# A change to a kernel

A Trainium2 kernel in raw Bass. Each change is traced through the code before it is run; then its result is given, and at the end why.

## The kernel

This version passes the check below. Parts that the changes do not touch are left out, as marked.

~~~python
from contextlib import ExitStack
import numpy as np
import concourse.bass as bass
from concourse import mybir
ALU = mybir.AluOpType
ACT = mybir.ActivationFunctionType
AX = mybir.AxisListType
F32 = mybir.dt.float32
BF16 = mybir.dt.bfloat16
F16 = mybir.dt.float16
P = 128
SLOTS = 8
IMGS = 8
L = 64
TILES = 4
TOK = IMGS * L
# ... lines 17 to 25 left out
FF = 1024
NF = FF // P
# ... lines 28 to 36 left out
def build(nc, x, tokW, tokb, wqkv, bqk, bv, rW1, rb1, rW2, rb2, gateW, eb, w1, w3, w2, s1, s3, s2,
          wat, wpr, wup, wdn, ident, par, sel, delta, rev64, cmask, ridx, iota64, rev8, out):
    with ExitStack() as ctx:
# ... lines 40 to 43 left out
        PS = ctx.enter_context(nc.psum_tensor("PS", [P, 8, 512], F32))
# ... lines 45 to 57 left out
        wup_s = sb("wup_s", [P, C, FF]); wdn_s = sb("wdn_s", [P, NF, E])
# ... lines 59 to 69 left out
        work = sb("work", [P, NF, TOK])
# ... lines 71 to 76 left out
        xT1 = sb("xT1", [P, C, TOK + L]); xT2 = sb("xT2", [P, C, TOK])
        qT = sb("qT", [P, C, TOK]); kM = sb("kM", [P, C, 2, TOK])
        vbuf = sb("vbuf", [P, TILES * HP * 2 * 2 * VW])
        Vb = vbuf[:, :].rearrange("p (j hp e v) -> p j hp e v", j=IMGS, hp=HP, e=2)
        V2 = vbuf[:, 0:TILES * NH * 2 * HD].rearrange("p (t h m) -> p t h m", t=TILES, h=NH)
        V2q = vbuf[:, 0:TILES * NH * 2 * HD].rearrange("p (x q d) -> p x q d", q=4, d=HD)
        h1T = sb("h1T", [P, TOK // 2])
        t1 = sb("t1", [P, L]); sg1 = sb("sg1", [P, L]); t2 = sb("t2", [P, L]); sg2 = sb("sg2", [P, L])
        wk = [sb(f"wk{i}", [P, L]) for i in range(3)]
        m8 = [sb(f"m8_{i}", [P, 8]) for i in range(5)]
        cand = sb("cand", [P, L]); selk = sb("selk", [P, L]); keep = sb("keep", [P, L]); bias = sb("bias", [P, L])
        mb = sb("mb", [P, 4, L], BF16)
        mx = sb("mx", [P, 2, NH])
        Pm = sb("Pm", [P, 2, NH * L]); PT = sb("PT", [P, 2, HP, P])
        rden = sb("rden", [P, NH]); yn = sb("yn", [P, E])
        th = sb("th", [P, C * TOK]); u = sb("u", [P, C * TOK]); hs = sb("hs", [P, C * TOK])
        sabs = sb("sabs", [P, 2]); thr = sb("thr", [P, 2]); nthr = sb("nthr", [P, 2])
        vr = sb("vr", [P, 2, TILES]); rq = sb("rq", [P, 2, TILES]); pq = sb("pq", [P, 2, TILES])
        rr = sb("rr", [P, TILES]); r4 = sb("r4", [P, TILES])
        msq = sb("msq", [P, TILES]); rg = sb("rg", [P, TILES])
        rge = sb("rge", [P, TILES]); rgi = sb("rgi", [P, TILES])
        lg = sb("lg", [P, SLOTS * TILES, NX])
        NT = SLOTS * TILES
        CH = 2 * NT
        RB = CH // 4
        flat = wup_s[:, :, :].rearrange("p c n -> p (c n)")
        rs = {n: flat[:, k * NT * NX:(k + 1) * NT * NX]
              for k, n in enumerate(("ex", "pr", "s", "m", "a", "b", "oh1", "oh2"))}
        r3 = {n: v[:, :].rearrange("p (t e) -> p t e", e=NX) for n, v in rs.items()}
        rsm = {n: sb("rv_" + n, [P, NT]) for n in ("mx", "sum", "inv", "m1", "c1", "m2", "c2")}
        gs, wins, gk, gd = (wdn_s[:, :, :].rearrange("p f n -> p (f n)")[:, k * NT * 4:(k + 1) * NT * 4]
                            .rearrange("p (t g) -> p t g", g=4) for k in range(4))
        cmp = sb("cmp", [P, NT])
        wt = sb("wt", [P, CH]); ei = sb("ei", [P, 2 * NT]); gg = sb("gg", [P, 2 * NT])
        code = sb("code", [P, CH + RB])
        cnt = sb("cnt", [P, NX]); off = sb("off", [P, NX])
        AC = [sb("AT", [P, 64]), sb("CT", [P, 64])]
        tabA = sb("tabA", [64, 2, HID], F16)
        one_hot = s1_h[:, :, :, :].rearrange("p k c n -> p (k c n)").rearrange("p (k e) -> p k e", k=RB)
        one_hot_T = w1_s[0:64, :, :, :].rearrange("p e c h -> p (e c h)")[:, NH * L:2 * NH * L].bitcast(F16)
        wz = wup_s[:, :, :].rearrange("p c n -> p (c n)")
        tz = wdn_s[:, :, :].rearrange("p f n -> p (f n)")
        one_hot_w = tz[:, 0:RB * 64].rearrange("p (k e) -> p k e", k=RB)
# ... lines 120 to 126 stand in the diff
        spare = work[:, 0:NF, :].rearrange("p (n k) t -> p n (k t)", n=2)
        wup_f = wup_s[:, :, :].rearrange("p c n -> p (c n)")
        wdn_f = wdn_s[:, :, :].rearrange("p f n -> p (f n)")
        half_q = wqkv_h[:, :, :, :].rearrange("p h c n -> p (h c n)")[:, 0:C * FF]
        half_t = tokW_h[:, :, :, :].rearrange("p h k n -> p (h k n)")[:, 0:NF * E]
        wup_t, wdn_t = half_q, half_t
        wup_h = half_q.rearrange("p (c n) -> p c n", c=C)
        wdn_h = half_t.rearrange("p (f n) -> p f n", f=NF)
        w2_f = w2_s[:, :, :].rearrange("p e n -> p (e n)")
        raw, splits, at = [], [], 0
        for area, group in ((w2_f, ((tokW_h, tokW),)), (wup_f, ((wqkv_h, wqkv),)),
                            (wdn_f, ((s1_h, s1), (s3_h, s3), (s2_h, s2), (rW1_h, rW1), (gateW_h, gateW))),
                            (w2_f, ((wat_h, wat),))):
            at = 0
            for dst, src in group:
                n = src.shape[1] * src.shape[2]
                raw.append((area[:, at:at + n].rearrange("p (c n) -> p c n", c=src.shape[1]), src))
                splits.append((raw[-1][0], dst[:, 0, :, :], dst[:, 1, :, :]))
                at += n
        splits = [splits[n] for n in (0, 1, 5, 6, 2, 3, 4, 7)]
        PARTS = 3
        part_k = [slice(p * KP // PARTS, (p + 1) * KP // PARTS) for p in range(PARTS)]
        p_hi, p_lo = (w[:, :, :, :].rearrange("p e c h -> p (e c h)")[:, 0:KP * TOK // 2].bitcast(F16)
                      .rearrange("p (k n) -> p k n", k=KP) for w in (w1_s, w3_s))
        x1b = xT1[:, :, :].bitcast(F16)
        x1_hi, x1_lo = x1b[:, :, 0:TOK + L], x1b[:, :, TOK + L:2 * (TOK + L)]
        thb = th[:, :].bitcast(F16).rearrange("p (c k n) -> p c k n", c=C, k=2)
        hs_hi, hs_lo = thb[:, :, 0, :], thb[:, :, 1, :]
        x8 = sb("x8", [P, C, NX])
        kT, qM = qT, kM
        F = Pm
        relu_s = (th, hs)
        lin = (u, late)
        diag = PT[:, 0, 0, 0:64]
        diag_out = PT[:, 1, 0:TILES, 0:64]
        Gb = work[:, :, :].bitcast(F16)
        G_hi, G_lo = Gb[:, :, 0:TOK], Gb[:, :, TOK:2 * TOK]
        G_both = Gb.rearrange("p f (k n) -> p f k n", k=2)
# ... lines 165 to 175 stand in the diff
        Bk_out, Bq_mm, Bq_out, Bs_mm, Bv_mm, Bv_out = sems("Bk_out Bq_mm Bq_out Bs_mm Bv_mm Bv_out")
        diag_ok, quad_ok = sems("diag_ok quad_ok")
        cnt_mm, cnt_ok, dn_mm, embed_mm, embed_out, f0_ok = sems("cnt_mm cnt_ok dn_mm embed_mm embed_out f0_ok")
        f2_ok, g_ok, gate_mm, gex_ok, gh_out, gl_ok = sems("f2_ok g_ok gate_mm gex_ok gh_out gl_ok")
        gl_out, gT_mm, gT_ok, h1_mm, h1_out, h2_ok, quadv_ok = sems("gl_out gT_mm gT_ok h1_mm h1_out h2_ok quadv_ok")
        h3_ok, h4_ok, h5_ok, high_w, hs_ok, hs_split, k_mm = sems("h3_ok h4_ok h5_ok high_w hs_ok hs_split k_mm")
        k_out, keep_ok, lg_ok, lin_ok, loaded_A, loaded_B = sems("k_out keep_ok lg_ok lin_ok loaded_A loaded_B")
        hs_high, linv_ok = sem("hs_high"), sem("linv_ok")
        loaded_embed, loaded_experts, loaded_wat, low_w = sems("loaded_embed loaded_experts loaded_wat low_w")
        mb_ok, msq_ok, oh_ok, ohT_mm, ohT_ok, nm3_ok = sems("mb_ok msq_ok oh_ok ohT_mm ohT_ok nm3_ok")
        p_exp, p_hi_ok, p_lo_ok, p_sub, patch_in, pr_mm = sems("p_exp p_hi_ok p_lo_ok p_sub patch_in pr_mm")
        pt_mm, pt_out, pv_mm, q_mm, q_out = sems("pt_mm pt_out pv_mm q_mm q_out")
        r4_step, r8_mm, r8_ok, racc_ok, rden_ok = sems("r4_step r8_mm r8_ok racc_ok rden_ok")
        relu_ok, rg_ok, rg_step, rl_mm, routed_step = sems("relu_ok rg_ok rg_step rl_mm routed_step")
        routed_zero, rsg1, rstd1_ok, rstd2_ok, rstd3_ok = sems("routed_zero rsg1 rstd1_ok rstd2_ok rstd3_ok")
        rstd4_ok, rt1, rt2, s_mm, selk_ok, setup_b = sems("rstd4_ok rt1 rt2 s_mm selk_ok setup_b")
        setup_v, sh_mm, weighted_ok = sems("setup_v sh_mm weighted_ok")
        silu_step, smax, ss_mm, stored = sems("silu_step smax ss_mm stored")
        tab_lo_ok, tab_mm, tab_ok, tab_t, tabT_ok, th_neg = sems("tab_lo_ok tab_mm tab_ok tab_t tabT_ok th_neg")
        th_ok, th_set, thr_ok, top_step, tz_ok, u_ok = sems("th_ok th_set thr_ok top_step tz_ok u_ok")
        up_mm, V2_zero, v_mm, v_out, ve1_mv, ve1_ok = sems("up_mm V2_zero v_mm v_out ve1_mv ve1_ok")
        ve1_st, ve2_mv, ve2_ok, ve2_st, ve3_mv, ve3_ok = sems("ve1_st ve2_mv ve2_ok ve2_st ve3_mv ve3_ok")
        ve3_st, ve4_mv, ve4_ok, ve4_st, wz_ok, x3T_a = sems("ve3_st ve4_mv ve4_ok ve4_st wz_ok x3T_a")
        x3T_mm, x3T_v, x4T_a, x4T_mm, x4T_v, x8_ok, xn1_ok = sems("x3T_mm x3T_v x4T_a x4T_mm x4T_v x8_ok xn1_ok")
        xn2_ok, xn3_ok, xn4_ok, xT1_a, xT1_mm, xT1_v = sems("xn2_ok xn3_ok xn4_ok xT1_a xT1_mm xT1_v")
        xT1_w, xT2_a, xT2_mm, xT2_v, Y_mm, y_out = sems("xT1_w xT2_a xT2_mm xT2_v Y_mm y_out")
        yT_out, z_mm = sems("yT_out z_mm")
        loaded_S, sel_ok = sem("loaded_S"), sem("sel_ok")
        part_in = [sem(f"part_in{p}") for p in range(PARTS)]
        v_bias = sem("v_bias")
        def first(g):
            return isinstance(g, int) and g == 0
        def in_reg(eng, value):
            return value if isinstance(value, int) else eng.to_reg(value)
        steps = {}
        def after(chain, n=1):
            steps[chain] = steps.get(chain, 0) + n
            return steps[chain]
        loads_embed = [(ident_s, ident), (tokb_s, tokb)]
        loads_A = [raw[1], (bqk_s, bqk), (par_s, par), (rb1_s[0:64, :], rb1), (rb1_s[64:P, :], rb1), (rW2c[0:64, :], rW2),
# ... lines 216 to 261 left out
        def _(pe):
            PASSES = ((0, 0), (1, 0), (0, 1))
            def rows_product(dst, halves_, rows, w, cols, chunks):
                for n, ((wi, xi), k) in enumerate((pa, k) for pa in PASSES for k in range(chunks)):
# ... lines 266 to 275 left out
            def embed_first():
                def part(p, t, passes):
# ... lines 278 to 284 left out
                for p in range(PARTS):
                    pe.wait_ge(high_w, p + 1)
                    pe.wait_ge(p_hi_ok, p + 1)
                    for t in range(TILES):
                        part(p, t, PASSES[0:1])
                    pe.wait_ge(low_w, p + 1)
                    pe.wait_ge(p_lo_ok, p + 1)
                    for t in range(TILES):
                        m = part(p, t, PASSES[1:])
# ... lines 294 to 304 left out
            def proj_T(bank, w, col, x, done, cols=P):
                for n, ((wi, xi), c) in enumerate((pa, c) for pa in PASSES for c in range(C)):
                    m = pe.matmul(PS[0:cols, bank, :], w[:, wi, c, col:col + cols], x[xi][:, c, 0:TOK],
                                  start=(n == 0), stop=(n == 3 * C - 1))
                m.then_inc(done, 1)
            def two_T(outs_, x, hi_sem, lo_sem, g):
                for c in range(C):
                    for wi, xi in PASSES:
                        if wi == 0:
                            pe.wait_ge((hi_sem, lo_sem)[xi], 2 * g + c + 1)
                        for bank, w, col, done in outs_:
                            m = pe.matmul(PS[:, bank, :], w[:, wi, c, col:col + P], x[xi][:, c, 0:TOK],
# ... lines 317 to 319 left out
            def A2(g, turn=lambda: None):
                if not first(g):
                    pe.wait_ge(y_out, TILES * g)
                two_T([(6 + o, wqkv_h, o * P, q_mm) for o in range(C)], (x1_hi, x1_lo), xT1_a, xT1_v, g)
                for n, ((wi, xi), c) in enumerate((pa, c) for pa in PASSES for c in range(C)):
                    for half in range(2):
                        m = pe.matmul(PS[half * 64:(half + 1) * 64, 4, 0:TOK // 2], rW1_h[:, wi, c, :],
                                      (x1_hi, x1_lo)[xi][:, c, half * TOK // 2:(half + 1) * TOK // 2],
# ... lines 328 to 340 left out
                if first(g):
# ... lines 342 to 347 left out
            def image_values(j):
                halves_ = (x1_hi, x1_lo)
                for n, ((wi, xi), c) in enumerate((pa, c) for pa in PASSES for c in range(C)):
# ... lines 351 to 404 left out
            def attend_first(g, nxt):
# ... lines 406 to 411 left out
                if nxt:
# ... lines 413 to 418 left out
                if nxt:
# ... lines 420 to 490 left out
            def routed_tables():
                pe.wait_ge(loaded_experts, 16 * len(loads_experts))
                pe.wait_ge(x8_ok, 2)
                for n, w in enumerate((w1_s, w3_s)):
# ... lines 495 to 521 left out
            def routed_gates(g):
                pe.wait_ge(racc_ok, g)
                pe.wait_ge(ohT_ok, g)
                for k in range(RB):
                    for part in range(2):
                        m = pe.matmul(PS[:, (2, 3, 0, 1)[k // 4], (k % 4) * P:(k % 4 + 1) * P],
                                      one_hot_T[:, k * P:(k + 1) * P], tabA[:, part, :],
                                      start=(part == 0), stop=(part == 1))
# ... lines 530 to 539 left out
            def B1_qk(g, before):
                pe.wait_ge(x3T_a, 2 * g + 2)
                pe.wait_ge(x3T_v, 2 * g + 2)
                for c in range(C):
                    if not first(g) and c == 1:
                        pe.wait_ge(h4_ok, 2 * g - 1)
                    proj_T(4 + c, wat_h, E + c * P, (x1_hi, x1_lo), Bk_mm)
                for c in range(C):
                    if before:
                        pe.wait_ge(h5_ok, TILES * (g - 2) + 2 * c + 2)
                    elif not first(g) and c == 0:
                        pe.wait_ge(h4_ok, 1)
                    proj_T(7 - c, wat_h, c * P, (x1_hi, x1_lo), Bq_mm)
            def B1_v(g, tiles):
                for t in tiles:
                    if t == 0:
                        pe.wait_ge(Bq_out, 4 * g + 2)
                    elif t == 2:
# ... lines 558 to 560 left out
            def B2_scores(g, t):
                if t == 0:
                    pe.wait_ge(Bk_out, 2 * g + 2)
                    pe.wait_ge(Bq_out, 4 * g + 4)
                elif t == 2:
                    pe.wait_ge(lin_ok, 3 * g + 1)
                    pe.wait_ge(linv_ok, g + 1)
                hb = (t % 2) * 256
                for upper in (True, False):
                    qs = slice(0, L) if upper else slice(0, 32)
                    at = slice(0, L) if upper else slice(L, 96)
                    for b in range(2):
                        for i in range(4):
                            r = slice(32 * i, 32 * i + 32)
                            masked = PS[b * L:(b + 1) * L, i, hb:hb + 256].rearrange("p (h q) -> p h q", q=L)
                            pe.matmul(masked[:, :, qs], keyb[r, int(upper), :], cmaskb[r, :, at], start=upper,
                                      stop=False, tile_position=(32 * i, b * L), skip_group_check=True)
                image_scores(t, kT, qM, hb).then_inc(Bs_mm, 1)
            def B2_values(g, pair):
                for t in (2 * pair, 2 * pair + 1):
                    count = in_reg(pe, TILES * g + t + 1)
                    pe.wait_ge(setup_v, 1)
                    pe.wait_ge(f2_ok, count)
                    for c in range(C):
                        for e in range(2):
                            for b in range(2):
                                for i in range(4):
                                    rows = slice(b * L, (b + 1) * L)
                                    at = i * E + c * P + e * L
                                    to = (t % 2) * P + c * L
                                    m = pe.matmul(PS[32 * i:32 * i + 32, 4 + b, to:to + L],
                                                  V2[rows, t, 4 * i + 2 * c + e, :], F[rows, t % 2, at:at + L],
                                                  start=(e == 0), stop=(e == 1), tile_position=(b * L, 32 * i),
                                                  skip_group_check=True)
                    m.then_inc(Y_mm, 1)
            def B2_proj(g, pair, bank):
                pe.wait_ge(yT_out, 2 * g + pair + 1)
                for t in (2 * pair, 2 * pair + 1):
                    for c in range(C):
                        m = pe.matmul(PS[:, bank, (t % 2) * E:(t % 2 + 1) * E], yT[:, t, c, :],
                                      wpr_s[:, c, :], start=(c == 0), stop=(c == C - 1))
                m.then_inc(pr_mm, 1)
            def B3_up(g, nxt):
                pe.wait_ge(x4T_a, 2 * g + 2)
                pe.wait_ge(x4T_v, 2 * g + 2)
# ... lines 606 to 619 stand in the diff
                        m = pe.matmul(PS[32 * i:32 * i + 32, 6, t * 64:(t + 1) * 64], G_hi[:, f, at:at + 32],
                                      G_both[:, f, :, at:at + 32], start=(f == 0 and t == 0), stop=(f == NF - 1),
                                      tile_position=(0, 32 * i), skip_group_check=True)
                if f == NF - 1:
                    m.then_inc(ss_mm, 1)
            def B3_down(g, tiles):
                for t in tiles:
                    if t == 2:
                        pe.wait_ge(msq_ok, TILES * g + TILES)
                    for k, (part, f) in enumerate((part, f) for part in (G_hi, G_lo) for f in range(NF)):
                        m = pe.matmul(PS[:, 7 - t // 2, (t % 2) * E:(t % 2 + 1) * E],
                                      part[:, f, t * P:(t + 1) * P], wdn_h[:, f, :],
# ... lines 632 to 639 stand in the diff
                            m = pe.matmul(PS[:, t, 0:E], part[:, f, t * P:(t + 1) * P], wdn_h[:, f, :],
                                          start=(f == 0 and part is G_hi), stop=(f == NF - 1 and part is G_lo))
                        if f == NF - 1:
                            m.then_inc(dn_mm, 1)
            def slot_B(g, prev, nxt, routed=None):
                B2_scores(g, 2)
                if not prev:
# ... lines 647 to 653 stand in the diff
                else:
                    pe.wait_ge(Bv_out, 2 * g + 2)
                    pe.wait_ge(tab_ok, 1)
                    pe.wait_ge(tabT_ok, 2)
                    pe.wait_ge(tab_lo_ok, 1)
                    pe.wait_ge(racc_ok, 1)
                B2_values(g, 0)
                if nxt:
                    pe.wait_ge(lin_ok, 3 * g + 3)
                    for c in range(C):
                        transpose_chunk(g + 1, c, xn1, X3_BANKS[c], xn3_ok, x3T_mm)
                B2_proj(g, 0, 5)
                if prev:
                    B3_down(g - 1, (2, 3))
                if routed in ("first", "batch"):
                    routed_turn(g)
                if nxt:
                    B1_qk(g + 1, prev)
                if routed in ("batch", "last"):
                    routed_sums(g)
                if nxt:
                    pe.wait_ge(Bk_out, 2 * g + 4)
                else:
                    pe.wait_ge(h4_ok, 2 * g + 1)
                B2_values(g, 1)
                if nxt:
                    B1_v(g + 1, (0,))
                B2_proj(g, 1, 4)
                if routed in ("first", "batch"):
                    routed_gates(g)
                elif routed:
                    routed_out()
                if nxt:
                    B1_v(g + 1, range(1, TILES))
                    pe.wait_ge(Bv_out, 2 * g + 3)
                else:
                    pe.wait_ge(h5_ok, TILES * g)
                transpose_in(g, xn2, 6, xn4_ok, x4T_mm)
                if nxt:
                    if routed in ("first", "batch"):
                        pe.wait_ge(wz_ok, 2 * g)
                    elif routed:
# ... lines 696 to 698 left out
                B3_up(g, nxt)
# ... lines 700 to 719 left out
            slot_B(1, True, True, routed="first")
# ... lines 721 to 727 left out
        def _(act):
            def a_A2(g, patches=lambda: None, last_x4=lambda: None):
                for c in range(C):
                    act.wait_ge(xT1_mm, 2 * g + c + 1)
                    act.activation(x1_hi[:, c, 0:TOK], PS[:, 5 - c, :], ACT.Copy).then_inc(xT1_a, 1)
# ... lines 733 to 738 left out
                act.activation(h1T[:, :], PS[:, 4, 0:TOK // 2], ACT.Relu, bias=rb1_s[:, :], scale=1 / WS).then_inc(h1_out, 1)
                keys(g, 0)
                if first(g):
# ... lines 742 to 748 left out
                for n in range(2):
                    act.wait_ge(v_mm, 8 * g + 4 * n + 4)
                    for e in range(2):
                        r = slice(e * L, (e + 1) * L)
                        act.activation(Vb[r, 4 * n:4 * n + 4, :, e, 0:HD],
                                       PS[r, 2 + n, :].rearrange("p (j hp d) -> p j hp d", j=4, d=HD), ACT.Copy)\
# ... lines 755 to 765 left out
            def turns(g, pair):
                for t in (2 * pair, 2 * pair + 1):
                    for half in range(2):
                        act.wait_ge(pt_mm, 2 * (TILES * g + t) + half + 1)
                        act.activation(PT[:, t % 2, 4 * half:4 * half + 4, :], PS[:, TURN_BANKS[t][half], :],
                                       ACT.Copy)\
                           .then_inc(pt_out, 1)
            def x4_high(g):
                for c in range(C):
                    act.wait_ge(xT2_mm, 2 * g + c + 1)
                    act.activation(x4_hi[:, c, :], PS[:, 6 + c, :], ACT.Copy).then_inc(xT2_a, 1)
            def a_A4(g):
                for c in range(C):
                    act.wait_ge(a_mm, 2 * g + c + 1)
                    act.activation(th[:, c * TOK:(c + 1) * TOK], PS[:, (5, 7)[c], :], ACT.Tanh, scale=0.5 / WS)\
                       .then_inc(th_ok, 1)
                for c in range(C):
                    act.wait_ge(hs_ok, 2 * g + c + 1)
                    act.activation(hs_hi[:, c, :], hs[:, c * TOK:(c + 1) * TOK], ACT.Copy).then_inc(hs_high, 1)
            def high_weights(n0, n1):
                for w, hi, lo in splits[n0:n1]:
                    act.activation(hi, w, ACT.Copy, scale=WS).then_inc(high_w, 1)
            def high_patches(g):
                act.wait_ge(patch_in, 16 * g)
                act.wait_ge(embed_mm, TILES * g)
                for k in range(2):
                    ks = slice(k * KP // 2, (k + 1) * KP // 2)
                    act.activation(p_hi[:, ks, :], patch[:, ks, :], ACT.Copy).then_inc(p_hi_ok, 1)
            for p in range(PARTS):
                act.wait_ge(part_in[p], 32)
                w, hi, lo = splits[0]
                act.activation(hi[:, part_k[p], :], w[:, part_k[p], :], ACT.Copy, scale=WS).then_inc(high_w, 1)
                act.activation(p_hi[:, part_k[p], :], patch[:, part_k[p], :], ACT.Copy).then_inc(p_hi_ok, 1)
# ... lines 799 to 817 left out
            def routed_tables():
                for n in range(2):
                    act.wait_ge(tab_mm, n + 1)
                    act.activation(AC[n][:, :], PS[:, 4 + 2 * n, 0:64], ACT.Copy).then_inc(tabT_ok, 1)
                act.wait_ge(tab_t, 1)
                act.activation(tabA[:, 0, :], PS[0:64, 4, 0:P], ACT.Copy).then_inc(tab_ok, 1)
            def one_hot_turned(g):
                act.wait_ge(ohT_mm, g)
                act.activation(one_hot_T, PH[0:64, :], ACT.Copy).then_inc(ohT_ok, 1)
# ... lines 827 to 829 left out
                act.activation(tz[:, cols], wz[:, cols], ACT.Tanh, scale=0.5).then_inc(tz_ok, 1)
            def a_norm3(g):
                act.wait_ge(nm3_ok, g)
                for t in range(TILES):
                    act.activation(xn1[:, t, :], H[:, TILES * g + t, :], ACT.Identity, bias=nm3[:, t:t + 1],
                                   scale=rstd[:, t:t + 1]).then_inc(xn3_ok, 1)
            def a_turned(g, pair):
                act.wait_ge(Y_mm, TILES * g + 2 * pair + 2)
                act.activation(yT[:, 2 * pair:2 * pair + 2, :, :].rearrange("p t c (b q) -> p b (t c) q", b=2),
                               PS[:, 4:6, 0:E].rearrange("p b (n q) -> p b n q", q=L), ACT.Copy, scale=1e-3)\
                   .then_inc(yT_out, 1)
            def a_B1_x(g):
                for c in range(C):
                    act.wait_ge(x3T_mm, 2 * g + c + 1)
                    bank = (FIRST_BANKS if first(g) else X3_BANKS)[c]
                    act.activation(x1_hi[:, c, 0:TOK], PS[:, bank, :], ACT.Copy).then_inc(x3T_a, 1)
            def a_B1_k(g):
                for c in range(C):
                    act.wait_ge(Bk_mm, 2 * g + c + 1)
                    act.activation(kT[:, c, :], PS[:, 4 + c, :], ACT.Copy, scale=1 / WS).then_inc(Bk_out, 1)
            def a_B1_q(g):
                for c in range(C):
                    act.wait_ge(Bq_mm, 2 * g + c + 1)
                    for e in range(2):
                        act.activation(qM[:, c, e, :], PS[:, 7 - c, :], ACT.Copy, scale=par_s[:, 2 + e:3 + e])\
                           .then_inc(Bq_out, 1)
            def a_B1_v(g, half):
                act.wait_ge(Bv_mm, TILES * g + 2 * half + 2)
                act.activation(V2q[:, NH * half:NH * half + NH, 0:4:3, :],
                               PS[:, (7, 5)[half], :].rearrange("p (x e d) -> p x e d", e=2, d=HD),
                               ACT.Copy, scale=1 / WS).then_inc(Bv_out, 1)
            def relus(g, t):
                hb = (t % 2) * 256
                if not (first(g) and t < 2):
                    act.wait_ge(f2_ok, TILES * g + t - 1)
                act.wait_ge(Bs_mm, TILES * g + 2 * (t // 2) + 2)
                act.activation(relu_s[t % 2][:, :], PS[:, 0:4, hb:hb + 256], ACT.Relu).then_inc(relu_ok, 1)
            def lins(g, t):
                hb = (t % 2) * 256
                act.activation(lin[t % 2][:, :], PS[:, 0:4, hb:hb + 256], ACT.Relu, scale=-0.01).then_inc(lin_ok, 1)
            def quads(g, t):
# ... lines 871 to 893 stand in the diff
                    quads(g, t)
                    lins(g, t)
                if nxt:
                    a_norm3(g + 1)
                a_turned(g, 0)
                if nxt:
                    a_B1_x(g + 1)
                if routed in ("first", "batch"):
                    one_hot_turned(g)
                if nxt:
                    a_B1_k(g + 1)
                    a_B1_q(g + 1)
                a_turned(g, 1)
                if nxt:
                    a_B1_v(g + 1, 0)
                if routed in ("first", "batch"):
                    routed_tanh(g, 0)
                a_B3_x(g)
                if nxt:
                    a_B1_v(g + 1, 1)
                if routed in ("first", "batch"):
                    routed_tanh(g, 1)
                a_B3(g, nxt)
            def a_B3_x(g):
                for c in range(C):
                    act.wait_ge(x4T_mm, 2 * g + c + 1)
                    act.activation(x4_hi[:, c, :], PS[:, 6 + c, :], ACT.Copy).then_inc(x4T_a, 1)
            act.wait_ge(loaded_B, 16 * len(loads_B))
            act.wait_ge(embed_mm, TILES * SLOTS)
            act.activation(spare[:, 0, :], wup_f, ACT.Abs, accum_out=sabs[:, 0:1]).then_inc(abs_ok, 1)
            act.activation(spare[:, 1, :], wdn_f, ACT.Abs, accum_out=sabs[:, 1:2]).then_inc(abs_ok, 1)
            turns(LAST, 0)
            exps(LAST, 1)
            turns(LAST, 1)
            a_B1_x(0)
            a_B1_k(0)
            a_B1_q(0)
            x4_high(LAST)
            a_A4(LAST)
            act.wait_ge(gl_ok, 1)
# ... lines 934 to 942 left out
            slot_B(1, True, True, routed="first")
# ... lines 944 to 949 left out
        def _(pool):
# ... lines 951 to 958 left out
            def p_mask(g):
                pool.wait_ge(bias_ok, g + 1)
                if not first(g):
# ... lines 962 to 990 left out
            def slot_B(g, prev, nxt, routed=None):
                if nxt:
# ... lines 993 to 998 left out
            slot_B(1, True, True, routed="first")
# ... lines 1000 to 1006 left out
        def _(dve):
# ... lines 1008 to 1027 left out
            def low_weights(n0, n1):
                for n, (w, hi, lo) in list(enumerate(splits))[n0:n1]:
                    dve.wait_ge(high_w, PARTS + n)
                    dve.scalar_tensor_tensor(out=lo, in0=w, scalar=WS, in1=hi, op0=ALU.mult, op1=ALU.subtract)\
                       .then_inc(low_w, 1)
            def setup_B():
# ... lines 1034 to 1046 left out
                for n, (w, ternary) in enumerate(((wup_f, wup_t), (wdn_f, wdn_t))):
                    dve.tensor_scalar(spare[:, n, :], w, nthr[:, n:n + 1], None, ALU.is_lt).then_inc(th_neg, 1)
                    dve.wait_ge(th_neg, n + 1)
                    dve.scalar_tensor_tensor(out=ternary, in0=w, scalar=thr[:, n:n + 1], in1=spare[:, n, :],
                                             op0=ALU.is_gt, op1=ALU.subtract).then_inc(thr_ok, 1)
# ... lines 1052 to 1062 left out
            def normalize(g, xn, mv_, scale, done, tiles=range(TILES)):
                for t in tiles:
                    dve.tensor_scalar(xn[:, t, :], H[:, TILES * g + t, :], mv_[:, t, 0:1], scale[:, t:t + 1],
                                      ALU.subtract, ALU.mult).then_inc(done, 1)
# ... lines 1067 to 1083 left out
            def x1_low(g):
                for c in range(C):
                    dve.wait_ge(xT1_a, 2 * g + c + 1)
                    dve.tensor_tensor(x1_lo[:, c, 0:TOK], PS[:, 5 - c, :], x1_hi[:, c, 0:TOK], ALU.subtract)\
# ... lines 1088 to 1091 left out
            def top_keys(g, last_x4):
# ... lines 1093 to 1124 left out
                if not first(g):
# ... lines 1126 to 1128 left out
            def soft(g, t):
# ... lines 1130 to 1135 left out
                if not (first(g) and t < 2):
                    dve.wait_ge(pt_mm, 2 * (TILES * g + t - 1))
                dve.tensor_tensor(Pm[:, t % 2, :].rearrange("p (i h k) -> p i h k", i=4, k=L),
                                  PS[:, 0:4, hb:hb + 256].rearrange("p i (h k) -> p i h k", k=L),
                                  mx[:, t % 2, :].rearrange("p (i h) -> p i h", i=4).unsqueeze(3)
                                  .broadcast_to([P, 4, 4, L]), ALU.subtract).then_inc(p_sub, 1)
# ... lines 1142 to 1161 left out
            def x2_low(g):
                for c in range(C):
                    dve.wait_ge(xT2_a, 2 * g + c + 1)
                    dve.tensor_tensor(x4_lo[:, c, :], PS[:, 6 + c, :], x4_hi[:, c, :], ALU.subtract)\
                       .then_inc(xT2_v, 1)
            def v_A4(g):
# ... lines 1168 to 1170 left out
                for c in range(C):
                    cols = slice(c * TOK, (c + 1) * TOK)
# ... lines 1173 to 1180 left out
                for c in range(C):
                    cols = slice(c * TOK, (c + 1) * TOK)
                    dve.wait_ge(hs_high, 2 * g + c + 1)
                    dve.tensor_tensor(hs_lo[:, c, :], hs[:, cols], hs_hi[:, c, :], ALU.subtract)\
# ... lines 1185 to 1196 left out
            def low_patches(g, parts=range(2)):
                for k in parts:
                    ks = slice(k * KP // 2, (k + 1) * KP // 2)
                    dve.wait_ge(p_hi_ok, PARTS + 2 * g - 1 + k)
                    dve.tensor_tensor(p_lo[:, ks, :], patch[:, ks, :], p_hi[:, ks, :], ALU.subtract).then_inc(p_lo_ok, 1)
            for p in range(PARTS):
                w, hi, lo = splits[0]
                dve.wait_ge(high_w, p + 1)
                dve.scalar_tensor_tensor(out=lo[:, part_k[p], :], in0=w[:, part_k[p], :], scalar=WS,
                                         in1=hi[:, part_k[p], :], op0=ALU.mult, op1=ALU.subtract).then_inc(low_w, 1)
                dve.wait_ge(p_hi_ok, p + 1)
                dve.tensor_tensor(p_lo[:, part_k[p], :], patch[:, part_k[p], :], p_hi[:, part_k[p], :],
                                  ALU.subtract).then_inc(p_lo_ok, 1)
# ... lines 1210 to 1266 left out
            def expert_logits():
                dve.tensor_reduce(rsm["mx"][:, :], lg[:, :, :], AX.X, ALU.max).then_inc(routed_step, 1)
                dve.wait_ge(routed_step, after("routed"))
                dve.tensor_tensor(r3["a"], lg[:, :, :], each(rsm["mx"]), ALU.subtract).then_inc(gl_ok, 1)
            def expert_choice(between):
# ... lines 1272 to 1286 left out
                for a in range(4):
                    for b in range(a + 1, 4):
# ... lines 1289 to 1292 left out
                        dve.tensor_tensor(wins[:, :, b], wins[:, :, b], cmp[:, :], ALU.subtract).then_inc(routed_step, 1)
# ... lines 1294 to 1304 left out
                for k, (src, oh, mxk, ck) in enumerate((("m", "oh1", "m1", "c1"), ("b", "oh2", "m2", "c2"))):
# ... lines 1306 to 1396 left out
            def v_x3T(g):
                for c in range(C):
                    dve.wait_ge(x3T_a, 2 * g + c + 1)
                    bank = (FIRST_BANKS if first(g) else X3_BANKS)[c]
                    dve.tensor_tensor(x1_lo[:, c, 0:TOK], PS[:, bank, :], x1_hi[:, c, 0:TOK], ALU.subtract)\
                       .then_inc(x3T_v, 1)
            def poly(g, t):
# ... lines 1404 to 1415 left out
                if not (first(g) and t < 2):
                    dve.wait_ge(Y_mm, TILES * g + t - 1)
                dve.scalar_tensor_tensor(out=F[:, t % 2, :], in0=lin[t % 2][:, :], scalar=1.0,
                                         in1=relu_s[t % 2][:, :], op0=ALU.is_le, op1=ALU.mult).then_inc(f2_ok, 1)
            def v_quads(g, t):
                dve.wait_ge(relu_ok, TILES * g + t + 1)
                v = relu_s[t % 2][:, :]
                dve.tensor_tensor(v, v, v, ALU.mult).then_inc(quadv_ok, 1)
            def v_lin(g):
                if not first(g):
                    dve.wait_ge(f2_ok, TILES * g)
                dve.wait_ge(lin_ok, 3 * g + 1)
                dve.tensor_scalar(lin[1][:, :].rearrange("p (i n) -> p i n", i=4), PS[:, 0:4, 256:512], 0.0, -0.01,
                                  ALU.min, ALU.mult).then_inc(linv_ok, 1)
            def projected(g, pair, bank):
                dve.wait_ge(pr_mm, 2 * g + pair + 1)
                rows2 = H[:, bass.ds(TILES * g + 2 * pair, 2), :]
                dve.tensor_tensor(rows2, rows2, PS[:, bank, :].rearrange("p (t n) -> p t n", t=2), ALU.add)\
                   .then_inc(h4_ok, 1)
            def stats4(g, pair):
                tiles = range(2 * pair, 2 * pair + 2)
                ts = slice(2 * pair, 2 * pair + 2)
                count = in_reg(dve, 2 * g + pair + 1)
                dve.wait_ge(setup_v, 1)
                dve.wait_ge(h4_ok, count)
                stats(g, st2, mv2, vr[:, 0, :], ve4_st, ve4_mv, ve4_ok, tiles)
                dve.tensor_copy(vr[:, 1, ts], mv2[:, ts, 1]).then_inc(ve4_ok, 1)
            def norm4(g, pair):
                tiles = range(2 * pair, 2 * pair + 2)
                ts = slice(2 * pair, 2 * pair + 2)
                dve.wait_ge(rstd4_ok, 2 * g + pair + 1)
                n = 8 * g + 4 * pair
                dve.tensor_tensor(rr[:, ts], rq[:, 1, ts], rq[:, 0, ts], ALU.mult).then_inc(r4_step, 1)
                dve.wait_ge(r4_step, n + 1)
                dve.tensor_scalar(rr[:, ts], rr[:, ts], 1e-8, None, ALU.add).then_inc(r4_step, 1)
                dve.wait_ge(r4_step, n + 2)
                dve.reciprocal(rr[:, ts], rr[:, ts]).then_inc(r4_step, 1)
                dve.wait_ge(r4_step, n + 3)
                dve.tensor_tensor(r4[:, ts], rr[:, ts], rq[:, 0, ts], ALU.mult).then_inc(r4_step, 1)
                dve.wait_ge(r4_step, n + 4)
                normalize(g, xn2, mv2, r4, xn4_ok, tiles)
            def v_x4T(g):
                for c in range(C):
# ... lines 1459 to 1469 stand in the diff
                    dve.wait_ge(ss_mm, g + 1)
                    dve.tensor_tensor_reduce(diag_out[:, t, :], PS[:, 6, t * 64:(t + 1) * 64], diag,
                                             1.0 / FF, 0.0, ALU.mult, ALU.add, msq[:, t:t + 1]).then_inc(msq_ok, 1)
            def one_over_rms(g):
                dve.wait_ge(rg_ok, g + 1)
                dve.tensor_scalar(rge[:, :], rg[:, :], 1e-8, None, ALU.add).then_inc(rg_step, 1)
                dve.wait_ge(rg_step, 2 * g + 1)
                dve.reciprocal(rgi[:, :], rge[:, :]).then_inc(rg_step, 1)
            def ffn_out(g, last=False):
                dve.wait_ge(rg_step, 2 * g + 2)
                for t in range(TILES):
                    dve.wait_ge(dn_mm, TILES * g + 2 * (t // 2) + 2)
                    at = TILES * g + t
                    rows = PS[:, t, 0:E] if last else PS[:, 7 - t // 2, (t % 2) * E:(t % 2 + 1) * E]
                    dve.scalar_tensor_tensor(out=H[:, at, :], in0=rows, scalar=rgi[:, t:t + 1], in1=H[:, at, :],
                                             op0=ALU.mult, op1=ALU.add).then_inc(h5_ok, 1)
            def stats3(g):
                stats(g, st, mv, ve, ve3_st, ve3_mv, ve3_ok)
            def slot_B(g, prev, nxt, routed=None):
                if nxt:
                    stats3(g + 1)
                if prev:
                    mean_squares(g - 1)
                if nxt:
                    minus_mean3(g + 1)
                if routed in ("batch", "last"):
                    weighted_hots(g)
                projected(g, 0, 5)
                if routed == "batch":
                    dve.wait_ge(weighted_ok, g - 1)
                if routed in ("first", "batch"):
                    one_hots(g - 1)
                if prev:
                    one_over_rms(g - 1)
                if nxt:
                    v_x3T(g + 1)
                if prev:
                    ffn_out(g - 1)
                poly(g, 2)
                poly(g, 3)
                stats4(g, 0)
                if routed in ("batch", "last"):
                    sums_in(g)
                norm4(g, 0)
                projected(g, 1, 4)
                stats4(g, 1)
                if routed == "last":
                    gated_sums()
                if routed in ("first", "batch"):
                    gates_in(g, (0,))
                norm4(g, 1)
                if routed in ("first", "batch"):
                    gates_in(g, (1,))
                elif routed:
                    routed_rows_in()
                v_x4T(g)
                if routed in ("first", "batch"):
                    silus(g)
                if nxt:
# ... lines 1529 to 1538 stand in the diff
            attend(LAST, 0)
            soft(LAST, 2)
            attend(LAST, 1)
            soft(LAST, 3)
            stats3(0)
            norm3(0)
            attend(LAST, 2)
            attend(LAST, 3)
            dve.tensor_reduce(diag[:, 0:32], ident_s[:, :].rearrange("p (b j) -> p j b", j=32), AX.X, ALU.add)\
               .then_inc(diag_ok, 1)
            dve.wait_ge(diag_ok, 1)
            dve.tensor_scalar(diag[:, 32:64], diag[:, 0:32], 2.0, None, ALU.mult).then_inc(diag_ok, 1)
            v_x3T(0)
            stats2(LAST)
            norm2(LAST)
            dve.memset(vbuf[:], 0.0).then_inc(V2_zero, 1)
            x2_low(LAST)
            for c in range(C):
                dve.tensor_copy(x8[:, c, :], PS[:, 6 + c, 0:NX]).then_inc(x8_ok, 1)
            v_A4(LAST)
            expert_logits()
            v_shared(LAST)
            def first_polys():
                v_quads(0, 0)
                v_quads(0, 1)
                v_lin(0)
                poly(0, 0)
                poly(0, 1)
            expert_choice(first_polys)
            dve.wait_ge(tab_ok, 1)
            dve.tensor_tensor(tabA[:, 1, :], PS[0:64, 4, 0:P], tabA[:, 0, :], ALU.subtract).then_inc(tab_lo_ok, 1)
            row_codes()
            slot_B(0, False, True)
            slot_B(1, True, True, routed="first")
            with dve.Fori(2, LAST - 2) as i:
                slot_B(i, True, True, routed="batch")
            slot_B(LAST - 2, True, True, routed="last")
            slot_B(LAST - 1, True, True)
            slot_B(LAST, True, False)
            mean_squares(LAST)
            one_over_rms(LAST)
            ffn_out(LAST, last=True)
def _layout(inputs):
# ... lines 1582 to 1586 left out
    x = a["x"].reshape(SLOTS, IMGS, 3, 8, 16, 8, 16).transpose(0, 2, 4, 6, 1, 3, 5).reshape(SLOTS, KP, P, TOK)
# ... lines 1588 to 1634 left out
~~~

## The check

Each version is built for the chip and then run in the instruction-level simulator with its race detector on. The run must end, and the outputs must be finite and agree with the reference within bounds. A version can fail by a data race, a semaphore race, a deadlock, NaN or inf, wrong values, a read of memory that it has not written, or a refusal by the build. The simulator fills memory that was never written with NaN and refuses most reads of bytes that still belong to an earlier tile.

## Change 1, to the kernel above

~~~diff
--- before.py
+++ after.py
@@ -120,7 +120,7 @@
         wz_k = wz.rearrange("p (k n) -> p k n", k=RB)
         PH = PS[:, 0:2, :].rearrange("p b n -> p (b n)").bitcast(F16)
         racc = sb("racc", [P, HID]); fold = sb("fold", [P, 64]); gT = sb("gT", [P, 64])
-        UP_BANKS = (4, 7, 5)
+        UP_BANKS = (6, 7, 4, 5)
         X3_BANKS = (2, 3)
         FIRST_BANKS = (4, 3)
         TURN_BANKS = ((4, 5), (4, 5), (0, 1), (2, 3))
@@ -165,11 +165,13 @@
         yT = xT2[:, :, :].rearrange("p c n -> p (c n)").rearrange("p (t c n) -> p t c n", t=TILES, c=C)
         x4b = xT2[:, :, :].bitcast(F16)
         x4_hi, x4_lo = x4b[:, :, 0:TOK], x4b[:, :, TOK:2 * TOK]
+        g_pairs = 3
         g_areas = (w3_s[:, :, :, :].rearrange("p e c h -> p (e c h)"),
                    w1_s[:, :, :, :].rearrange("p e c h -> p (e c h)")[:, 0:2 * TOK],
                    wqkv_h[:, :, :, :].rearrange("p h c n -> p (h c n)")[:, C * FF:C * FF + 2 * TOK].bitcast(F32),
                    tokW_h[:, :, :, :].rearrange("p h k n -> p (h k n)")[:, NF * E:NF * E + 2 * TOK].bitcast(F32))
         g32 = [area[:, k * TOK:(k + 1) * TOK] for area in g_areas for k in range(area.shape[1] // TOK)]
+        g32_two = [g_areas[0][:, 0:2 * TOK], g_areas[0][:, 2 * TOK:4 * TOK], g_areas[1]]
         def sems(names):
             return (sem(n) for n in names.split())
         a_mm, setup_mm, abs_ok, acc_mm, b_mm, bias_ok, Bk_mm = sems("a_mm setup_mm abs_ok acc_mm b_mm bias_ok Bk_mm")
@@ -606,14 +608,17 @@
                 for f in range(NF):
                     if f == 2 and nxt:
                         pe.wait_ge(Bv_out, 2 * g + 4)
-                    if f >= 3:
-                        pe.wait_ge(g_ok, NF * g + f - 2)
+                    if f == 4:
+                        pe.wait_ge(g_ok, 5 * g + 1)
+                    elif f == 6:
+                        pe.wait_ge(g_ok, 5 * g + 2)
                     for k, (part, c) in enumerate((part, c) for part in (x4_hi, x4_lo) for c in range(C)):
-                        m = pe.matmul(PS[:, UP_BANKS[f % 3], :], wup_h[:, c, f * P:(f + 1) * P], part[:, c, :],
+                        m = pe.matmul(PS[:, UP_BANKS[f % 4], :], wup_h[:, c, f * P:(f + 1) * P], part[:, c, :],
                                       start=(k == 0), stop=(k == 2 * C - 1))
                     m.then_inc(up_mm, 1)
             def gram(g, f):
-                pe.wait_ge(gl_out, NF * g + f + 1)
+                if f % 2 == 0 or f == NF - 1:
+                    pe.wait_ge(gl_out, 5 * g + (f // 2 + 1 if f < 7 else 5))
                 for t in range(TILES):
                     for i in range(4):
                         at = t * P + 32 * i
@@ -632,8 +637,8 @@
                                       start=(k == 0), stop=(k == 2 * NF - 1))
                     m.then_inc(dn_mm, 1)
             def B3_down_last(g):
+                pe.wait_ge(g_ok, 5 * g + 3)
                 for f in range(NF):
-                    pe.wait_ge(gl_out, NF * g + f + 1)
                     gram(g, f)
                     for t in range(TILES):
                         for part in (G_hi, G_lo):
@@ -647,7 +652,7 @@
                     routed_count()
                 B2_scores(g, 3)
                 if prev:
-                    pe.wait_ge(g_ok, NF * g)
+                    pe.wait_ge(g_ok, 5 * g)
                     for f in range(NF):
                         gram(g - 1, f)
                     B3_down(g - 1, (0, 1))
@@ -871,23 +876,33 @@
                 act.wait_ge(relu_ok, TILES * g + t + 1)
                 v = relu_s[t % 2][:, :]
                 act.activation(v, v, ACT.Square).then_inc(quad_ok, 1)
-            def g_high(g, f):
-                act.wait_ge(g_ok, NF * g + f + 1)
-                act.activation(G_hi[:, f, :], g32[f], ACT.Copy).then_inc(gh_out, 1)
+            def g_two(p):
+                return [(g32_two[p].rearrange("p (f n) -> p f n", f=2), G_hi[:, 2 * p:2 * p + 2, :])] if p < g_pairs\
+                    else [(g32[f], G_hi[:, f, :]) for f in (6, 7)]
+            def gelus(g, p):
+                act.wait_ge(up_mm, NF * g + 2 * p + 2)
+                if p == 0 and not first(g):
+                    act.wait_ge(gl_out, 5 * g)
+                if p < g_pairs:
+                    act.activation(g_two(p)[0][0], PS[:, 6 - 2 * (p % 2):8 - 2 * (p % 2), :], ACT.Gelu).then_inc(g_ok, 1)
+                else:
+                    for f in (6, 7):
+                        act.activation(g32[f], PS[:, f - 2, :], ACT.Gelu).then_inc(g_ok, 1)
+            def g_high(g, p):
+                for n, (part, high) in enumerate(g_two(p)):
+                    act.wait_ge(g_ok, 5 * g + p + n + 1)
+                    act.activation(high, part, ACT.Copy).then_inc(gh_out, 1)
             def a_B3(g, nxt):
                 if nxt:
                     relus(g + 1, 0)
-                for f in range(NF):
-                    act.wait_ge(up_mm, NF * g + f + 1)
-                    if f == 0 and not first(g):
-                        act.wait_ge(gl_out, NF * g)
-                    act.activation(g32[f], PS[:, UP_BANKS[f % 3], :], ACT.Gelu).then_inc(g_ok, 1)
-                    if f == 0 and nxt:
+                for p in range(NF // 2):
+                    gelus(g, p)
+                    if p == 0 and nxt:
                         relus(g + 1, 1)
                         lins(g + 1, 0)
-                    if f > 0:
-                        g_high(g, f - 1)
-                g_high(g, NF - 1)
+                    if p > 0:
+                        g_high(g, p - 1)
+                g_high(g, NF // 2 - 1)
             def slot_B(g, prev, nxt, routed=None):
                 for t in (2, 3):
                     relus(g, t)
@@ -1459,11 +1474,15 @@
                     dve.wait_ge(x4T_a, 2 * g + c + 1)
                     dve.tensor_tensor(x4_lo[:, c, :], PS[:, 6 + c, :], x4_hi[:, c, :], ALU.subtract)\
                        .then_inc(x4T_v, 1)
-            def g_parts(g, f0, f1):
-                for f in range(f0, f1):
-                    dve.wait_ge(gh_out, NF * g + f + 1)
-                    dve.tensor_tensor(G_lo[:, f, :], g32[f], G_hi[:, f, :], ALU.subtract)\
-                       .then_inc(gl_out, 1)
+            def g_parts(g, pairs):
+                for p in pairs:
+                    for n, f in enumerate((2 * p,) if p < g_pairs else (6, 7)):
+                        dve.wait_ge(gh_out, 5 * g + p + n + 1)
+                        if p < g_pairs:
+                            dve.tensor_tensor(G_lo[:, f:f + 2, :], g32_two[p].rearrange("p (f n) -> p f n", f=2),
+                                              G_hi[:, f:f + 2, :], ALU.subtract).then_inc(gl_out, 1)
+                        else:
+                            dve.tensor_tensor(G_lo[:, f, :], g32[f], G_hi[:, f, :], ALU.subtract).then_inc(gl_out, 1)
             def mean_squares(g):
                 dve.wait_ge(diag_ok, 2)
                 for t in range(TILES):
@@ -1529,10 +1548,10 @@
                     v_quads(g + 1, 0)
                     v_quads(g + 1, 1)
                     v_lin(g + 1)
-                g_parts(g, 0, 4)
+                g_parts(g, (0, 1))
                 if nxt:
                     poly(g + 1, 0)
-                g_parts(g, 4, NF)
+                g_parts(g, (2, 3))
                 if nxt:
                     poly(g + 1, 1)
             setup_B()
~~~

### Trace

1. Hunks in order.
- `UP_BANKS` goes from three banks (4, 7, 5) to four (6, 7, 4, 5).
- `g_pairs = 3` and `g32_two` are new: two-tile views of `g_areas[0]` and `g_areas[1]`.
- `B3_up` waits on `g_ok` only at f = 4 and f = 6. `gram` waits on `gl_out` at even f and at f = 7.
- `B3_down_last` waits `g_ok` at 5g+3 once, and its own `gl_out` wait goes.
- `slot_B` on PE waits `g_ok` at 5g.
- ACT gains `g_two`, `gelus` and a pairwise `g_high`; `a_B3` loops over pairs.
- DVE `g_parts` takes pairs, and its calls become (0, 1) and (2, 3).

2. Increments per slot. `gelus` gives `g_ok` one increment for each of p = 0, 1, 2 and two for p = 3, so 5. `g_high` gives `gh_out` 1+1+1+2 = 5. `g_parts` gives `gl_out` 1+1+1+2 = 5. After slots 0..g-1 each stands at 5g, the base used in every changed wait on these three. In the left-out lines, any remaining wait on these three cannot be seen.

3. Do the individual thresholds name the right tiles? `g_high` waits 5g+p+n+1: 1, 2, 3, then 4 and 5, matching f pairs 01, 23, 45, then 6, 7. `g_parts` uses the same formula on `gh_out`. In `gram`, `5 * g + (f // 2 + 1 if f < 7 else 5)` gives 1 at f=0, 2 at f=2, 3 at f=4, 4 at f=6 and 5 at f=7. Odd f = 1, 3, 5 are covered by the wait one f earlier, since one DVE instruction wrote both halves. In slot 3, `gram(2, 6)` waits 14, which is f = 6 of slot 2. Correct. Each semaphore has one producing engine, so no other increment can fill a count.

4. Bank mapping between PE and ACT. PE writes f = 0..7 to 6, 7, 4, 5, 6, 7, 4, 5. ACT reads `PS[:, 6 - 2 * (p % 2):8 - 2 * (p % 2), :]`: p=0 reads 6:8, p=1 reads 4:6, p=2 reads 6:8. For p=3, `PS[:, f - 2, :]` reads 4 and 5 for f = 6 and 7. The wait `up_mm` at 8g+2p+2 covers both writes of the pair. All agree.

5. Reuse of up banks. f=4 rewrites bank 6 after `g_ok` 5g+1 (p=0 read finished), and f=5 rewrites 7 behind the same wait. f=6 and f=7 rewrite 4 and 5 after 5g+2 (p=1 finished). PE therefore never writes a bank under an ACT read of the same pair.

6. Bank 6 is new for the up product and is now first. Who holds it? `transpose_in(g, xn2, 6, ...)` fills 6 and 7; ACT and DVE read them in `a_B3_x` and `v_x4T`. `B3_up` starts with `pe.wait_ge(x4T_a, 2 * g + 2)` and `pe.wait_ge(x4T_v, 2 * g + 2)`, so both readers are done. Earlier users of 6 and 7 (down product, q, v) had to clear before that transpose: `h5_ok` in `B1_qk` or at the last slot, and `Bv_out` 2g+3. That closes banks 6 and 7.

7. Banks 4 and 5 move to f = 2 and 3. Bank 5 holds the second half of v; `if f == 2 and nxt: pe.wait_ge(Bv_out, 2 * g + 4)` precedes both. Bank 4 holds the second projection; `projected(g, 1, 4)` reads it before `stats4(g, 1)` and `norm4(g, 1)`, on which `xn4_ok` and the transpose depend. With `nxt` false, bank 5 was last read by `a_turned(g, 1)`, upstream of that projection.

8. After the up products, the next slot's `gram(g - 1, f)` writes bank 6, and the down product writes 7 then 6. `pe.wait_ge(g_ok, 5 * g)` requires all five Gelu reads. `B2_values(g, 0)` on banks 4 and 5 stands behind the same wait. The second half of the down product still waits `msq_ok` before reusing bank 6.

9. Could `B3_down_last` hit bank 6 early? It waits only 5g+3, while p=3 may be running. By then p=0 and p=2 have finished with 6 and 7, and p=3 reads 4 and 5. The gram writes bank 6 and the down product writes banks 0 to 3, so there is no overlap. The removed `gl_out` wait repeated the one in `gram`, which is called just before each f's matmuls; for f = 1, 3, 5 the pair wait holds.

10. Buffer lengths. `g32` lists TOK-wide pieces in area order. `g32[6]` and `g32[7]` are in `g_areas[2]` and `[3]` only if `g_areas[0]` yields four pieces; the slice to 4*TOK in `g32_two` rests on the same size. The last two areas are 2*TOK half-width columns viewed as F32, one piece each, `g_areas[1]` is two, and NF = 8 tiles were indexed before, so `g_areas[0]` supplies at least four. If it supplied more, `g32[6]` would lie elsewhere. The expert weight declaration is left out, but `one_hot_T` slicing the same kind of flat array from NH*L to 2*NH*L points to 2048 = 4*512.

11. Reuse of Gelu buffers. `gelus` at p=0 waits `gl_out` 5g, so the prior slot's DVE reads of g32 and G_hi are over. PE reads of G_hi and G_lo in `B3_down(g - 1, (2, 3))` come before the up matmuls; the TensorE page of the Trainium skill says matmuls finish in program order, so `up_mm` orders ACT after them. DVE's G_lo write follows via `gh_out`.

12. Deadlock? ACT order in `a_B3`: relus(g+1,0), Gelu p0, relus(g+1,1), lins(g+1,0), Gelu p1, high 0, Gelu p2, high 1, Gelu p3, high 2, high 3. Gelu p0 needs f=0,1, with no `g_ok` wait. PE's f=2 wait needs `a_B1_v(g + 1, 1)`, earlier on ACT. Gelu p1 needs f=2,3, free of `g_ok`; Gelu p2 needs f=4,5, released by p0; Gelu p3 by p1. DVE's `v_quads` and `v_lin` need relus and lins after p0, none of which waits on this slot's `gl_out`. The relu waits on scores were already at the head of `a_B3`, before any Gelu, so those scores do not hang on a later Gelu. No cycle appears.

13. Operand legality. Gelu input is [P, 2, 512] from PSUM and its output is [P, 2, 512] F32 in SBUF; unchanged code already reads four banks in one ACT instruction. `G_hi[:, 2p:2p+2, :]` is a strided F16 view of matching shape. The DVE subtraction has three [P, 2, 512] SBUF operands, all from partition 0, so quadrants agree. The ternary in `g_two` returns a one-entry list for p < 3 and two entries for p = 3. Multiples such as 5*g from a loop register resemble the existing `3 * g + 1`.

14. Weighing: no fault was found. The riskiest new access is the f=0 matmul into bank 6, just vacated by x4; `pe.wait_ge(x4T_v, 2 * g + 2)` closes it. Residual doubt lies in unseen lines that may still count by NF*g. The forecast is a pass.

Verdict before the run: it passes the check (chance of passing: 88 in 100).

### Result

The version passed the check.

## Why change 1 passed

A near version failed with a data race:

~~~text
PsumBankConflict: PSUM bank conflict (core 0): Activation READ(PS) and the earlier PE WRITE(PS) both use PSUM bank 6, partitions 0-31, and nothing orders them: the earlier instruction is PE instruction #8556 and engine Activation is only synchronized with PE instructions through #8527.
Prior Instruction I-5593 :  PE Matmult out=[dt.float32@PS_set+3136:[[4096, 32], [1, 64]]] in=[dt.float16@work_set+1152:[[8192, 128], [512, 2], [1, 32]], dt.float16@work_set+1152:[[8192, 128], [1, 32]]] start_tensor_calc=False stop_tensor_calc=False tile_size=(128, 32) tile_position=(0, 0) 
[cut]
~~~

From that version to this one:

~~~diff
--- before.py
+++ after.py
@@ -121,5 +121,5 @@
         PH = PS[:, 0:2, :].rearrange("p b n -> p (b n)").bitcast(F16)
         racc = sb("racc", [P, HID]); fold = sb("fold", [P, 64]); gT = sb("gT", [P, 64])
-        UP_BANKS = (4, 5, 6, 7)
+        UP_BANKS = (6, 7, 4, 5)
         X3_BANKS = (2, 3)
         FIRST_BANKS = (4, 3)
@@ -607,5 +607,5 @@
                 pe.wait_ge(x4T_v, 2 * g + 2)
                 for f in range(NF):
-                    if f == 1 and nxt:
+                    if f == 2 and nxt:
                         pe.wait_ge(Bv_out, 2 * g + 4)
                     if f == 4:
@@ -638,4 +638,5 @@
                     m.then_inc(dn_mm, 1)
             def B3_down_last(g):
+                pe.wait_ge(g_ok, 5 * g + 3)
                 for f in range(NF):
                     gram(g, f)
@@ -884,8 +885,8 @@
                     act.wait_ge(gl_out, 5 * g)
                 if p < g_pairs:
-                    act.activation(g_two(p)[0][0], PS[:, 4 + 2 * (p % 2):6 + 2 * (p % 2), :], ACT.Gelu).then_inc(g_ok, 1)
+                    act.activation(g_two(p)[0][0], PS[:, 6 - 2 * (p % 2):8 - 2 * (p % 2), :], ACT.Gelu).then_inc(g_ok, 1)
                 else:
                     for f in (6, 7):
-                        act.activation(g32[f], PS[:, f, :], ACT.Gelu).then_inc(g_ok, 1)
+                        act.activation(g32[f], PS[:, f - 2, :], ACT.Gelu).then_inc(g_ok, 1)
             def g_high(g, p):
                 for n, (part, high) in enumerate(g_two(p)):
~~~

The likeliest break is in the last slot, where `B3_down_last` puts the gram sums in bank 6 while Gelu may still read that bank.

Two things keep it right. The order `UP_BANKS = (6, 7, 4, 5)` makes the final Gelus, f = 6 and 7, read banks 4 and 5. And `pe.wait_ge(g_ok, 5 * g + 3)` holds the first gram until the p = 2 Gelu has finished with banks 6 and 7. `gram`'s own wait is too weak: its first `gl_out` follows the first `g_high`, which ACT issues before the p = 2 Gelu.

The near version read f = 6 from bank 6 and had no such wait. Its message names a PE write at `PS_set+3136` = 6·512 + 64, which is bank 6, t = 1. The operand `work_set+1152` = 1024 + 128 gives f = 1, t = 1. The ACT reader is not named; it is likely the f = 6 Gelu, ordered only after the up products. In the other slots `pe.wait_ge(g_ok, 5 * g)` precedes the grams.

The starting kernel's `UP_BANKS = (4, 7, 5)` left bank 6 out. The rule is in the message, and the PSUM page agrees: engines sharing a bank and quadrant must be ordered. Either half of the repair alone is not run.

On a chip. No chip run of this version is shown, and a pass in the simulator leaves that open.

The trace in hindsight. The forecast was right, and step 9 decided it: it names the gram in bank 6, the 5g+3 wait, and the p = 3 reads in banks 4 and 5. Step 14 ranks the f = 0 matmul into bank 6 as riskiest, although the near version's failure lies at the place step 9 closes. Step 10 rested on the left-out expert weight shape and inferred 2048 = 4·512, hence 4 + 2 + 1 + 1 = 8 pieces. Step 2 left open whether unseen lines still count by NF. The simulator pass shows that neither doubt produced a fault there.

To carry over. When a change gives a PSUM bank to a new producer and reader, check every other writer of that bank, including the version of the loop for the last slot, for a wait on the new reader's completion and not merely on a later stage of an earlier tile.
